# Longer peeled prologue for the expert pipeline on all engines, with block loads issued ahead of stores on the sync queue

A Trainium2 kernel in raw Bass, reviewed for correctness before it was run.

## The reference

~~~python
import numpy as np
import jax
import jax.numpy as jnp
def _softmax(x, axis=-1):
    return jax.nn.softmax(x, axis=axis)
def _gelu(x):
    return jax.nn.gelu(x, approximate=True)
def _silu(x):
    return jax.nn.silu(x)
def _sigmoid(x):
    return jax.nn.sigmoid(x)
def _layernorm(x, axis=-1, eps=1e-05):
    m = jnp.mean(x, axis=axis, keepdims=True)
    v = jnp.var(x, axis=axis, keepdims=True)
    return (x - m) / jnp.sqrt(v + eps)
def _scatter_add(tgt, idx, src, axis=0):
    return tgt.at[idx].add(src)
def _segment_sum(src, seg, n):
    return jax.ops.segment_sum(src, seg, n)
kernel_name = 'mk_macaron_d1_jaxref_r8_60652c'
def setup_inputs(seed: int=0):
    np.random.seed(seed)
    _w = jnp.asarray
    def _L0_attn_setup():
        import jax, jax.numpy as jnp
        import numpy as np
        B, S, D = (4, 256, 128)
        key = jax.random.key(seed)
        k1, k2, k3, k4 = jax.random.split(key, 4)
        x = jax.random.normal(k1, (B, S, D), dtype=jnp.float32)
        Qw = jax.random.normal(k2, (D, D), dtype=jnp.float32) / 40
        Kw = jax.random.normal(k3, (D, D), dtype=jnp.float32) / 40
        Vw = jax.random.normal(k4, (D, D), dtype=jnp.float32) / 40
        return {'x': x, 'Qw': Qw, 'Kw': Kw, 'Vw': Vw}
    _L0_attn_in = _L0_attn_setup()
    def _L0_ffn_setup():
        import jax, jax.numpy as jnp
        import numpy as np
        B, S, D, H, E = (2, 256, 128, 512, 8)
        key = jax.random.key(seed)
        k0, k1, k2, k3 = jax.random.split(key, 4)
        x = jax.random.normal(k0, (B, S, D), dtype=jnp.float32)
        router_w = jax.random.normal(k1, (E, D), dtype=jnp.float32) * 0.02
        w1 = jax.random.normal(k2, (E, D, H), dtype=jnp.float32) * 0.02
        w2 = jax.random.normal(k3, (E, H, D), dtype=jnp.float32) * 0.02
        return {'x': x, 'router_w': router_w, 'w1': w1, 'w2': w2}
    _L0_ffn_in = _L0_ffn_setup()
    _d = {'L0_attn_x': _L0_attn_in['x'], 'L0_attn_Qw': _L0_attn_in['Qw'], 'L0_attn_Kw': _L0_attn_in['Kw'], 'L0_attn_Vw': _L0_attn_in['Vw'], 'L0_ffn_router_w': _L0_ffn_in['router_w'], 'L0_ffn_w1': _L0_ffn_in['w1'], 'L0_ffn_w2': _L0_ffn_in['w2']}
    _x0 = _d['L0_attn_x']
    _d['L0_attn_x'] = jax.random.normal(jax.random.fold_in(jax.random.key(seed), 1), (4, 512, 128), dtype=_x0.dtype)
    del _x0
    return _d
def reference(L0_attn_x, L0_attn_Qw, L0_attn_Kw, L0_attn_Vw, L0_ffn_router_w, L0_ffn_w1, L0_ffn_w2):
    def _L0_attn_ref(x, Qw, Kw, Vw):
        import jax, jax.numpy as jnp
        import numpy as np
        B, S, D = (4, 256, 128)
        Q = x @ Qw
        K = x @ Kw
        V = x @ Vw
        d = x.shape[-1]
        S_len = x.shape[-2]
        mask = jnp.where(jnp.tril(jnp.ones((S_len, S_len), dtype=x.dtype)) == 0, -jnp.inf, 0.0).astype(x.dtype)
        scores = jnp.einsum('bqd,bkd->bqk', Q, K) / jnp.sqrt(jnp.asarray(d, x.dtype))
        scores = scores + mask
        attn = jax.nn.softmax(scores, axis=-1)
        return jnp.einsum('bqk,bkd->bqd', attn, V)
    def _L0_ffn_ref(x, router_w, w1, w2):
        import jax, jax.numpy as jnp
        import numpy as np
        B, S, D, H, E = (2, 256, 128, 512, 8)
        b, s, d = x.shape
        e = router_w.shape[0]
        xf = x.reshape(-1, d)
        probs = jax.nn.softmax(xf @ router_w.T, axis=-1)
        topv, topi = jax.lax.top_k(probs, 2)
        topv = topv / (topv.sum(axis=-1, keepdims=True) + 1e-09)
        cw = (jax.nn.one_hot(topi, e, dtype=xf.dtype) * topv[..., None]).sum(axis=1)
        h = jax.nn.gelu(jnp.einsum('td,edh->teh', xf, w1), approximate=False)
        y = jnp.einsum('teh,ehd->ted', h, w2)
        out = jnp.einsum('te,ted->td', cw, y)
        return out.reshape(b, s, d)
    x = L0_attn_x
    x = x + 0.5 * _L0_ffn_ref(_layernorm(x, axis=-1), L0_ffn_router_w, L0_ffn_w1, L0_ffn_w2)
    x = x + _L0_attn_ref(_layernorm(x, axis=-1), L0_attn_Qw, L0_attn_Kw, L0_attn_Vw)
    x = x + 0.5 * _L0_ffn_ref(_layernorm(x, axis=-1), L0_ffn_router_w, L0_ffn_w1, L0_ffn_w2)
    return x
_drawn_inputs = setup_inputs
def setup_inputs(seed=0):
    import zlib
    import numpy as np
    out = dict(_drawn_inputs(seed))
    spreads = {}
    factors = {'L0_attn_Qw': 8.0, 'L0_attn_Kw': 8.0}
    for name, (base, spread) in spreads.items():
        noise = np.random.default_rng([zlib.crc32(name.encode()), seed]).standard_normal(out[name].shape)
        drawn = base * np.exp(spread * noise) if base else spread * noise
        out[name] = jnp.asarray(drawn.astype(out[name].dtype))
    for name, factor in factors.items():
        out[name] = (out[name] * factor).astype(out[name].dtype)
    return out
~~~

## The kernel before

This version passed the check below.

~~~python
from contextlib import ExitStack
import concourse.bass as bass
from concourse import mybir
F32 = mybir.dt.float32
F32R = mybir.dt.float32r
BF16 = mybir.dt.bfloat16
I32 = mybir.dt.int32
ALU = mybir.AluOpType
ACT = mybir.ActivationFunctionType
AX = mybir.AxisListType.X
P = 128
D = 128
H = 512
E = 8
TOP = 2
BATCH, SEQ = 4, 512
TILES = BATCH * SEQ // P
GROUPS = 2
GT = TILES // GROUPS
HALF = GT // 2
HC = H // P
MAX_BLOCKS = (GT * P * TOP + (P - 1) * E) // P
LAG = 3
UNROLL = 4
LOOPS = (MAX_BLOCKS - LAG) // UNROLL
assert LOOPS * UNROLL + LAG == MAX_BLOCKS
LN_EPS = 1e-5
TOPK_EPS = 1e-9
SCORE_SCALE = float(D) ** -0.5
MASKED = -3.0e38
RSQRT_MAGIC = float(0x5F3759DF)
NEWTON_STEPS = 3
def macaron(nc, x, q_w, k_w, v_w, router_w, w1, w2, out):
    with ExitStack() as ctx:
        def sb(name, shape, dt=F32):
            return ctx.enter_context(nc.sbuf_tensor(name, shape, dt))
        def sem(name):
            return ctx.enter_context(nc.semaphore(name))
        slots_in = [nc.dram_tensor(f"slots_in{g}", (MAX_BLOCKS * P, D), F32).ap() for g in range(GROUPS)]
        slots_out = [nc.dram_tensor(f"slots_out{g}", (MAX_BLOCKS * P, D), F32).ap() for g in range(GROUPS)]
        w1_raw, w2_raw = sb("w1_raw", [P, E, H]), sb("w2_raw", [P, E, HC, D])
        w1_hi, w1_lo = sb("w1_hi", [P, E * H], F32R), sb("w1_lo", [P, E * H], F32R)
        w2_hi, w2_lo = sb("w2_hi", [P, E * H], F32R), sb("w2_lo", [P, E * H], F32R)
        qw, kw, vw = sb("qw", [P, D]), sb("kw", [P, D]), sb("vw", [P, D])
        router_rows, router_T = sb("router_rows", [E, D]), sb("router_T", [P, E])
        ident, ident16 = sb("ident", [P, P]), sb("ident16", [P, P], BF16)
        before16 = sb("before16", [P, P], BF16)
        ones16 = sb("ones16", [P, P], BF16)
        causal16 = sb("causal16", [P, P], BF16)
        rev_e = sb("rev_e", [P, E])
        block_floor = sb("block_floor", [P, E, GT])
        block_no = sb("block_no", [1, MAX_BLOCKS, E - 1])
        zeros = sb("zeros", [P, MAX_BLOCKS * D])
        xs = sb("xs", [P, TILES, D])
        xn = [sb(f"xn{g}", [P, GT, D]) for g in range(GROUPS)]
        stats, moments = sb("stats", [P, GT, 6]), sb("moments", [P, GT, 2])
        var_eps, rstd, newton = sb("var_eps", [P, GT]), sb("rstd", [P, GT]), sb("newton", [P, GT])
        half_bits = sb("half_bits", [P, GT], I32)
        nT = sb("nT", [P, 2, HALF * P])
        logit, shifted, expd = sb("logit", [P, GT, E]), sb("shifted", [P, GT, E]), sb("expd", [P, GT, E])
        key, logit2, work = sb("key", [P, GT, E]), sb("logit2", [P, GT, E]), sb("work", [P, GT, E])
        pick1, pick2 = sb("pick1", [P, GT, E]), sb("pick2", [P, GT, E])
        picked16 = sb("picked16", [P, GT, E], BF16)
        top, best = sb("top", [P, GT]), sb("best", [P, GT])
        prob1, prob2, den = sb("prob1", [P, GT]), sb("prob2", [P, GT]), sb("den", [P, GT])
        gate = [sb(f"gate{g}", [P, TOP, GT]) for g in range(GROUPS)]
        over = sb("over", [P, E, GT])
        n_blocks, last_block, first_block = sb("n_blocks", [P, E]), sb("last_block", [P, E]), sb("first_block", [P, E])
        slot = sb("slot", [P, GT, E])
        slot_f = sb("slot_f", [P, TOP, GT])
        slot_of = [sb(f"slot_of{g}", [P, TOP, GT], I32) for g in range(GROUPS)]
        past = sb("past", [1, MAX_BLOCKS, E - 1])
        expert_f = sb("expert_f", [1, MAX_BLOCKS])
        expert_at = [sb(f"expert_at{g}", [1, MAX_BLOCKS], I32) for g in range(GROUPS)]
        xb = [sb(f"xb{k}", [P, D]) for k in range(UNROLL)]
        xT_hi = [sb(f"xT_hi{k}", [P, P], F32R) for k in range(2)]
        xT_lo = [sb(f"xT_lo{k}", [P, P], F32R) for k in range(2)]
        act = [sb(f"act{k}", [P, H]) for k in range(2)]
        aT_hi = [sb(f"aT_hi{k}", [P, H], F32R) for k in range(2)]
        aT_lo = [sb(f"aT_lo{k}", [P, H], F32R) for k in range(2)]
        yb = [sb(f"yb{k}", [P, D]) for k in range(UNROLL)]
        y_rows = [sb(f"y_rows{g}", [P, GT, TOP, D]) for g in range(GROUPS)]
        QT, KT, V = sb("QT", [P, SEQ]), sb("KT", [P, SEQ]), sb("V", [P, HALF, D])
        probs = [sb(f"probs{k}", [P, SEQ]) for k in range(2)]
        probs_T = sb("probs_T", [P, SEQ])
        neg_max, exp_bias = sb("neg_max", [P, TILES]), sb("exp_bias", [P, TILES])
        row_sum, row_inv = sb("row_sum", [P, TILES]), sb("row_inv", [P, TILES])
        bank = [ctx.enter_context(nc.psum_tensor(f"bank{k}", [P, 512], F32)) for k in range(8)]
        xT_ps, h_ps, aT_ps, y_ps = bank[0:2], bank[2:4], bank[4:6], bank[6:8]
        nT_ps = bank[0:2]
        logit_ps, rank_ps, count_ps, router_ps = bank[2], bank[3], bank[4], bank[5]
        q_ps, k_ps, v_ps, s_ps, pT_ps, o_ps = bank[2], bank[3], bank[4], bank[5:7], bank[7], bank[0:2]
        x_in = [sem(f"x_in{g}") for g in range(GROUPS)]
        router_in, attn_w_in, w1_in, w2_in = sem("router_in"), sem("attn_w_in"), sem("w1_in"), sem("w2_in")
        consts, zeros_set, slots_zeroed = sem("consts"), sem("zeros_set"), sem("slots_zeroed")
        router_T_ps, router_T_sb = sem("router_T_ps"), sem("router_T_sb")
        w_hi_done, w_lo_done = sem("w_hi_done"), sem("w_lo_done")
        dve_step = sem("dve_step")
        normed, nT_written, nT_copied, nT_used = sem("normed"), sem("nT_written"), sem("nT_copied"), sem("nT_used")
        shifted_ready, expd_ready = sem("shifted_ready"), sem("expd_ready")
        picked_ready, ranked, routed = sem("picked_ready"), sem("ranked"), sem("routed")
        scattered = [sem(f"scattered{g}") for g in range(GROUPS)]
        gathered = [[sem(f"gathered{g}_{t}") for t in range(GT)] for g in range(GROUPS)]
        x_loaded = [sem(f"x_loaded{k}") for k in range(UNROLL)]
        y_stored = [sem(f"y_stored{k}") for k in range(UNROLL)]
        xT_ready, xhi_ready, xlo_ready = sem("xT_ready"), sem("xhi_ready"), sem("xlo_ready")
        h_ready, act_ready, aT_ready = sem("h_ready"), sem("act_ready"), sem("aT_ready")
        ahi_ready, alo_ready, y_ready, y_copied = sem("ahi_ready"), sem("alo_ready"), sem("y_ready"), sem("y_copied")
        q_written, k_written = sem("q_written"), sem("k_written")
        q_copied, k_copied, v_copied = sem("q_copied"), sem("k_copied"), sem("v_copied")
        scored, bias_ready, exped = sem("scored"), sem("bias_ready"), sem("exped")
        pT_written, pT_copied, o_written, attended = sem("pT_written"), sem("pT_copied"), sem("o_written"), sem("attended")
        combined, out_stored = sem("combined"), sem("out_stored")
        block = ctx.enter_context(nc.Block())
        NORM_OF_ROUTE = [0, 1, 3, 5]
        NORM_OF_ATTEND = [2, 4]
        def group_tiles(g):
            return range(g * GT, (g + 1) * GT)
        def nth(c, i):
            return c + UNROLL * i
        def uses(c, i):
            return c // UNROLL + 1 + i
        def run_steps(eng, p, step):
            base = p * MAX_BLOCKS
            for s in range(LAG):
                step([L for L in range(LAG + 1) if s - L >= 0], base + s, s, 0)
            with eng.Fori(0, LOOPS) as i:
                for j in range(UNROLL):
                    step(list(range(LAG + 1)), base + LAG + j, LAG + j, i)
            for s in range(MAX_BLOCKS, MAX_BLOCKS + LAG):
                step([L for L in range(LAG + 1) if s - L < MAX_BLOCKS], base + s, s, 0)
        @block.sync
        def _(sp):
            x_tiles = x.rearrange("b (t p) d -> p (b t) d", p=P)
            for g in range(GROUPS):
                for h in range(2):
                    t0 = g * GT + h * HALF
                    sp.dma_start(xs[:, t0:t0 + HALF, :], x_tiles[:, t0:t0 + HALF, :]).then_inc(x_in[g], 16)
                if g == 0:
                    sp.dma_start(router_rows[:], router_w).then_inc(router_in, 16)
            for e in range(0, E, 2):
                sp.dma_start(w1_raw[:, e:e + 2, :], w1[e:e + 2].rearrange("e d h -> d e h")).then_inc(w1_in, 16)
            for e in range(0, E, 2):
                sp.dma_start(w2_raw[:, e:e + 2], w2[e:e + 2].rearrange("e (c p) d -> p e c d", p=P)).then_inc(w2_in, 16)
            for dst, src in ((qw, q_w), (kw, k_w), (vw, v_w)):
                sp.dma_start(dst[:], src).then_inc(attn_w_in, 16)
            def load(g, b, c, i):
                k = c % UNROLL
                if c >= UNROLL:
                    sp.wait_ge(xT_ready, nth(c, i) - UNROLL + 1)
                sp.dma_start(xb[k][:], slots_in[g][bass.ds(b * P, P), :]).then_inc(x_loaded[k], 16)
            def store(g, b, c, i):
                k = c % UNROLL
                sp.wait_ge(y_copied, nth(c, i) + 1)
                sp.dma_start(slots_out[g][bass.ds(b * P, P), :], yb[k][:]).then_inc(y_stored[k], 16)
            def expert_phase(p):
                g = p % GROUPS
                base = p * MAX_BLOCKS
                sp.wait_ge(scattered[g], 16 * TOP * GT * (p // GROUPS + 1))
                for b in range(UNROLL):
                    load(g, b, base + b, 0)
                with sp.Fori(0, LOOPS - 1) as i:
                    for j in range(UNROLL):
                        store(g, j + UNROLL * i, base + j, i)
                        load(g, j + UNROLL * (i + 1), base + j + UNROLL, i)
                for b in range(UNROLL * (LOOPS - 1), MAX_BLOCKS):
                    store(g, b, base + b, 0)
                    if b + UNROLL < MAX_BLOCKS:
                        load(g, b + UNROLL, base + b + UNROLL, 0)
            for p in range(2 * GROUPS):
                expert_phase(p)
            o_tiles = out.rearrange("b (t p) d -> p (b t) d", p=P)
            for g in range(GROUPS):
                for h in range(2):
                    t0 = g * GT + h * HALF
                    sp.wait_ge(combined, (GROUPS + g) * GT + (h + 1) * HALF)
                    sp.dma_start(o_tiles[:, t0:t0 + HALF, :], xs[:, t0:t0 + HALF, :]).then_inc(out_stored, 16)
            sp.wait_ge(out_stored, 16 * 2 * GROUPS)
        @block.gpsimd
        def _(pool):
            pool.memset(zeros[:], 0.0).then_inc(zeros_set, 1)
            pool.memset(ident[:], 0.0).then_inc(consts, 1)
            pool.memset(ident16[:], 0.0).then_inc(consts, 1)
            pool.memset(before16[:], 1.0).then_inc(consts, 1)
            pool.memset(ones16[:], 1.0).then_inc(consts, 1)
            pool.memset(causal16[:], 0.0).then_inc(consts, 1)
            pool.wait_ge(consts, 5)
            for m in (ident, ident16):
                pool.affine_select(out=m[:], in_=m[:], compare_op=ALU.not_equal, fill=1.0, base=0,
                                   pattern=[[-1, P]], channel_multiplier=1).then_inc(consts, 1)
            pool.affine_select(out=before16[:], in_=before16[:], compare_op=ALU.is_gt, fill=0.0, base=0,
                               pattern=[[1, P]], channel_multiplier=-1).then_inc(consts, 1)
            pool.affine_select(out=causal16[:], in_=causal16[:], compare_op=ALU.is_ge, fill=MASKED, base=0,
                               pattern=[[-1, P]], channel_multiplier=1).then_inc(consts, 1)
            pool.iota(rev_e[:], [[-1, E]], base=E, channel_multiplier=0,
                      allow_small_or_imprecise_dtypes=True).then_inc(consts, 1)
            pool.iota(block_floor[:], [[0, E], [P, GT]], base=0, channel_multiplier=0,
                      allow_small_or_imprecise_dtypes=True).then_inc(consts, 1)
            pool.iota(block_no[:], [[1, MAX_BLOCKS], [0, E - 1]], base=0, channel_multiplier=0,
                      allow_small_or_imprecise_dtypes=True).then_inc(consts, 1)
            pool.wait_ge(zeros_set, 1)
            for g in range(GROUPS):
                pool.dma_start(slots_in[g].rearrange("(p n) d -> p (n d)", p=P), zeros[:]).then_inc(slots_zeroed, 16)
            pool.wait_ge(slots_zeroed, 16 * GROUPS)
            def scatter(r):
                g = r % GROUPS
                pool.wait_ge(routed, r + 1)
                for t in range(GT):
                    for k in range(TOP):
                        pool.indirect_dma_start(
                            slots_in[g], bass.IndirectOffsetOnAxis(ap=slot_of[g][:, k, t:t + 1], axis=0),
                            xn[g][:, t, :], None).then_inc(scattered[g], 16)
            def gather(p):
                g = p % GROUPS
                for k in range(UNROLL):
                    done = len([G for G in range((p + 1) * MAX_BLOCKS) if G % UNROLL == k])
                    pool.wait_ge(y_stored[k], 16 * done)
                for t in range(GT):
                    for k in range(TOP):
                        pool.indirect_dma_start(
                            y_rows[g][:, t, k, :], None, slots_out[g],
                            bass.IndirectOffsetOnAxis(ap=slot_of[g][:, k, t:t + 1], axis=0)
                        ).then_inc(gathered[g][t], 16)
            scatter(0)
            scatter(1)
            gather(0)
            gather(1)
            scatter(2)
            scatter(3)
            gather(2)
            gather(3)
        @block.scalar
        def _(sc):
            def copy_nT(n, h):
                idx = 2 * n + h
                sc.wait_ge(nT_written, idx + 1)
                if idx >= 2:
                    sc.wait_ge(nT_used, idx - 1)
                nc.scalar.copy(nT[:, h, :], nT_ps[h][:]).then_inc(nT_copied, 1)
            def route(r):
                for h in range(2):
                    copy_nT(NORM_OF_ROUTE[r], h)
                sc.wait_ge(shifted_ready, r + 1)
                nc.scalar.activation(expd[:], shifted[:], ACT.Exp).then_inc(expd_ready, 1)
            def split_weights():
                for src, dst, arrived in ((w1_raw[:].rearrange("p e h -> p (e h)"), w1_hi, w1_in),
                                          (w2_raw[:].rearrange("p e c d -> p (e c d)"), w2_hi, w2_in)):
                    sc.wait_ge(arrived, 16 * E // 2)
                    for q in range(4):
                        part = slice(q * E * H // 4, (q + 1) * E * H // 4)
                        nc.scalar.copy(dst[:, part], src[:, part]).then_inc(w_hi_done, 1)
            def expert_step(stages, c, b, i):
                if 1 in stages:
                    G, k = nth(c - 1, i), (c - 1) % 2
                    sc.wait_ge(h_ready, G + 1)
                    if c - 1 >= 2:
                        sc.wait_ge(aT_ready, G - 1)
                    nc.scalar.activation(act[k][:], h_ps[k][:], ACT.Gelu).then_inc(act_ready, 1)
                if 2 in stages:
                    G, k = nth(c - 2, i), (c - 2) % 2
                    sc.wait_ge(aT_ready, G + 1)
                    if c - 2 >= 2:
                        sc.wait_ge(y_ready, G - 1)
                    nc.scalar.copy(aT_hi[k][:], aT_ps[k][:]).then_inc(ahi_ready, 1)
            def attend(a):
                for h in range(2):
                    copy_nT(NORM_OF_ATTEND[a], h)
                for h in range(2):
                    B = 2 * a + h
                    sc.wait_ge(q_written, B + 1)
                    if B:
                        sc.wait_ge(scored, HALF * B)
                    nc.scalar.copy(QT[:], q_ps[:]).then_inc(q_copied, 1)
                    sc.wait_ge(nT_used, 2 * NORM_OF_ATTEND[a] + h + 1)
                    if B:
                        sc.wait_ge(o_written, HALF * B)
                    nc.scalar.copy(V[:].rearrange("p t d -> p (t d)"), v_ps[:]).then_inc(v_copied, 1)
                    def soften(i):
                        Q, w = HALF * B + i, (i + 1) * P
                        sc.wait_ge(bias_ready, Q + 1)
                        if Q >= 2:
                            sc.wait_ge(pT_written, Q - 1)
                        nc.scalar.activation(probs[Q % 2][:, 0:w], s_ps[Q % 2][:, 0:w], ACT.Exp,
                                             bias=exp_bias[:, Q:Q + 1], scale=SCORE_SCALE,
                                             accum_out=row_sum[:, Q:Q + 1]).then_inc(exped, 1)
                    def copy_pT(i):
                        Q, w = HALF * B + i, (i + 1) * P
                        sc.wait_ge(pT_written, Q + 1)
                        if Q:
                            sc.wait_ge(o_written, Q)
                        nc.scalar.copy(probs_T[:, 0:w], pT_ps[:, 0:w]).then_inc(pT_copied, 1)
                    soften(0)
                    for i in range(HALF):
                        if i + 1 < HALF:
                            soften(i + 1)
                        copy_pT(i)
            sc.wait_ge(router_T_ps, 1)
            nc.scalar.copy(router_T[:], router_ps[:, 0:E]).then_inc(router_T_sb, 1)
            route(0)
            route(1)
            split_weights()
            run_steps(sc, 0, expert_step)
            run_steps(sc, 1, expert_step)
            attend(0)
            route(2)
            attend(1)
            route(3)
            run_steps(sc, 2, expert_step)
            run_steps(sc, 3, expert_step)
        @block.vector
        def _(dve):
            v = nc.vector
            steps = [0]
            def then(ins):
                ins.then_inc(dve_step, 1)
                steps[0] += 1
                dve.wait_ge(dve_step, steps[0])
                return ins
            def normalise(n, g):
                t0 = g * GT
                for t in range(GT):
                    last = v.bn_stats(stats[:, t, :], xs[:, t0 + t, :])
                then(last)
                for t in range(GT):
                    last = v.bn_aggr(moments[:, t, :], stats[:, t, :])
                then(last)
                then(v.tensor_scalar(var_eps[:], moments[:, :, 1], LN_EPS, None, ALU.add))
                then(v.tensor_scalar(half_bits[:], var_eps[:].bitcast(I32), 1, None, ALU.logical_shift_right))
                then(v.tensor_scalar(rstd[:].bitcast(I32), half_bits[:], -1.0, RSQRT_MAGIC, ALU.mult, ALU.add))
                for _ in range(NEWTON_STEPS):
                    then(v.tensor_tensor(newton[:], rstd[:], rstd[:], ALU.mult))
                    then(v.scalar_tensor_tensor(newton[:], newton[:], -0.5, var_eps[:], ALU.mult, ALU.mult))
                    then(v.scalar_tensor_tensor(rstd[:], newton[:], 1.5, rstd[:], ALU.add, ALU.mult))
                for t in range(GT):
                    v.tensor_scalar(xn[g][:, t, :], xs[:, t0 + t, :], moments[:, t, 0:1], rstd[:, t:t + 1],
                                    ALU.subtract, ALU.mult).then_inc(normed, 1)
            def per_tile(a):
                return a[:].unsqueeze(2).to_broadcast([P, GT, E])
            def pick(scores, chosen):
                then(v.tensor_reduce(top[:], scores[:], AX, ALU.max))
                then(v.tensor_tensor(key[:], scores[:], per_tile(top), ALU.is_equal))
                then(v.tensor_tensor(key[:], key[:], rev_e[:].unsqueeze(1).to_broadcast([P, GT, E]), ALU.mult))
                then(v.tensor_reduce(best[:], key[:], AX, ALU.max))
                then(v.tensor_tensor(chosen[:], key[:], per_tile(best), ALU.is_equal))
            def route(r):
                g, n = r % GROUPS, NORM_OF_ROUTE[r]
                normalise(n, g)
                dve.wait_ge(nT_used, 2 * n + 2)
                then(v.tensor_copy(logit[:], logit_ps[:, 0:GT * E].rearrange("p (t e) -> p t e", e=E)))
                then(v.tensor_reduce(top[:], logit[:], AX, ALU.max))
                v.tensor_tensor(shifted[:], logit[:], per_tile(top), ALU.subtract).then_inc(shifted_ready, 1)
                dve.wait_ge(shifted_ready, r + 1)
                pick(logit, pick1)
                then(v.scalar_tensor_tensor(logit2[:], pick1[:], MASKED, logit[:], ALU.mult, ALU.add))
                pick(logit2, pick2)
                v.tensor_tensor(picked16[:], pick1[:], pick2[:], ALU.add).then_inc(picked_ready, 1)
                dve.wait_ge(expd_ready, r + 1)
                then(v.tensor_reduce(den[:], expd[:], AX, ALU.add))
                then(v.reciprocal(prob1[:], den[:]))
                then(v.tensor_tensor(work[:], expd[:], pick2[:], ALU.mult))
                then(v.tensor_reduce(prob2[:], work[:], AX, ALU.add))
                then(v.tensor_tensor(prob2[:], prob2[:], prob1[:], ALU.mult))
                then(v.scalar_tensor_tensor(den[:], prob1[:], TOPK_EPS, prob2[:], ALU.add, ALU.add))
                then(v.reciprocal(den[:], den[:]))
                then(v.scalar_tensor_tensor(gate[g][:, 0, :], prob1[:], 0.5, den[:], ALU.mult, ALU.mult))
                then(v.scalar_tensor_tensor(gate[g][:, 1, :], prob2[:], 0.5, den[:], ALU.mult, ALU.mult))
                dve.wait_ge(ranked, r + 1)
                then(v.tensor_tensor(over[:], count_ps[:, 0:E].unsqueeze(2).to_broadcast([P, E, GT]),
                                     block_floor[:], ALU.is_gt))
                then(v.tensor_reduce(n_blocks[:], over[:], AX, ALU.add))
                then(v.tensor_tensor_scan(last_block[:], n_blocks[:], n_blocks[:], 0.0, ALU.add, ALU.bypass))
                then(v.tensor_tensor(first_block[:], last_block[:], n_blocks[:], ALU.subtract))
                then(v.scalar_tensor_tensor(
                    slot[:], first_block[:].unsqueeze(1).to_broadcast([P, GT, E]), float(P),
                    rank_ps[:, 0:GT * E].rearrange("p (t e) -> p t e", e=E), ALU.mult, ALU.add))
                for k, chosen in enumerate((pick1, pick2)):
                    then(v.tensor_tensor(work[:], slot[:], chosen[:], ALU.mult))
                    then(v.tensor_reduce(slot_f[:, k, :], work[:], AX, ALU.add))
                then(v.tensor_copy(slot_of[g][:], slot_f[:]))
                then(v.tensor_tensor(past[:], block_no[:],
                                     last_block[0:1, 0:E - 1].unsqueeze(1).to_broadcast([1, MAX_BLOCKS, E - 1]),
                                     ALU.is_ge))
                then(v.tensor_reduce(expert_f[:], past[:], AX, ALU.add))
                v.tensor_scalar(expert_at[g][:], expert_f[:], float(H), None, ALU.mult).then_inc(routed, 1)
            def split_weights():
                part_no = 0
                for src, hi, lo in ((w1_raw[:].rearrange("p e h -> p (e h)"), w1_hi, w1_lo),
                                    (w2_raw[:].rearrange("p e c d -> p (e c d)"), w2_hi, w2_lo)):
                    for q in range(4):
                        part = slice(q * E * H // 4, (q + 1) * E * H // 4)
                        part_no += 1
                        dve.wait_ge(w_hi_done, part_no)
                        v.tensor_tensor(lo[:, part], src[:, part], hi[:, part].bitcast(F32),
                                        ALU.subtract).then_inc(w_lo_done, 1)
            def expert_step(stages, c, b, i):
                if 0 in stages:
                    G, k = nth(c, i), c % 2
                    dve.wait_ge(xT_ready, G + 1)
                    if c >= 2:
                        dve.wait_ge(h_ready, G - 1)
                    v.tensor_copy(xT_hi[k][:], xT_ps[k][:, 0:P]).then_inc(xhi_ready, 1)
                    dve.wait_ge(xhi_ready, G + 1)
                    v.tensor_tensor(xT_lo[k][:], xT_ps[k][:, 0:P], xT_hi[k][:].bitcast(F32),
                                    ALU.subtract).then_inc(xlo_ready, 1)
                if 2 in stages:
                    G, k = nth(c - 2, i), (c - 2) % 2
                    dve.wait_ge(ahi_ready, G + 1)
                    if c - 2 >= 2:
                        dve.wait_ge(y_ready, G - 1)
                    v.tensor_tensor(aT_lo[k][:], aT_ps[k][:], aT_hi[k][:].bitcast(F32),
                                    ALU.subtract).then_inc(alo_ready, 1)
                if 3 in stages:
                    c3 = c - 3
                    G, k = nth(c3, i), c3 % UNROLL
                    dve.wait_ge(y_ready, G + 1)
                    if c3 >= UNROLL:
                        dve.wait_ge(y_stored[k], 16 * (uses(c3, i) - 1))
                    v.tensor_copy(yb[k][:], y_ps[c3 % 2][:, 0:D]).then_inc(y_copied, 1)
            def combine(p):
                g = p % GROUPS
                for t in range(GT):
                    tile = xs[:, g * GT + t, :]
                    dve.wait_ge(gathered[g][t], 16 * TOP * (p // GROUPS + 1))
                    then(v.scalar_tensor_tensor(tile, y_rows[g][:, t, 0, :], gate[g][:, 0, t:t + 1], tile,
                                                ALU.mult, ALU.add))
                    v.scalar_tensor_tensor(tile, y_rows[g][:, t, 1, :], gate[g][:, 1, t:t + 1], tile,
                                           ALU.mult, ALU.add).then_inc(combined, 1)
                dve.wait_ge(combined, (p + 1) * GT)
            def attend(a):
                normalise(NORM_OF_ATTEND[a], a)
                for h in range(2):
                    B = 2 * a + h
                    dve.wait_ge(k_written, B + 1)
                    if B:
                        dve.wait_ge(scored, HALF * B)
                    v.tensor_copy(KT[:], k_ps[:]).then_inc(k_copied, 1)
                    def maxima(i):
                        Q, w = HALF * B + i, (i + 1) * P
                        dve.wait_ge(scored, Q + 1)
                        then(v.reduce_max(neg_max[:, Q:Q + 1], s_ps[Q % 2][:, 0:w], AX, negate=True))
                        v.tensor_scalar(exp_bias[:, Q:Q + 1], neg_max[:, Q:Q + 1], SCORE_SCALE, None,
                                        ALU.mult).then_inc(bias_ready, 1)
                    def finish(i):
                        Q = HALF * B + i
                        dve.wait_ge(exped, Q + 1)
                        then(v.reciprocal(row_inv[:, Q:Q + 1], row_sum[:, Q:Q + 1]))
                        dve.wait_ge(o_written, Q + 1)
                        v.scalar_tensor_tensor(xs[:, Q, :], o_ps[Q % 2][:, 0:D], row_inv[:, Q:Q + 1],
                                               xs[:, Q, :], ALU.mult, ALU.add).then_inc(attended, 1)
                    maxima(0)
                    for i in range(HALF):
                        if i + 1 < HALF:
                            maxima(i + 1)
                        finish(i)
                dve.wait_ge(attended, GT * (a + 1))
            dve.wait_ge(consts, 12)
            dve.wait_ge(x_in[0], 32)
            route(0)
            dve.wait_ge(x_in[1], 32)
            route(1)
            split_weights()
            run_steps(dve, 0, expert_step)
            run_steps(dve, 1, expert_step)
            dve.wait_ge(scattered[0], 16 * TOP * GT)
            combine(0)
            attend(0)
            route(2)
            dve.wait_ge(scattered[1], 16 * TOP * GT)
            combine(1)
            attend(1)
            route(3)
            run_steps(dve, 2, expert_step)
            run_steps(dve, 3, expert_step)
            combine(2)
            combine(3)
        @block.tensor
        def _(pe):
            def transpose_normed(n, g):
                for h in range(2):
                    idx = 2 * n + h
                    if idx >= 2:
                        pe.wait_ge(nT_copied, idx - 1)
                    for t in range(HALF):
                        pe.wait_ge(normed, n * GT + h * HALF + t + 1)
                        mm = nc.tensor.transpose(nT_ps[h][:, t * P:(t + 1) * P], xn[g][:, h * HALF + t, :], ident[:])
                    mm.then_inc(nT_written, 1)
            def route(r):
                g, n = r % GROUPS, NORM_OF_ROUTE[r]
                transpose_normed(n, g)
                if r:
                    pe.wait_ge(routed, r)
                for h in range(2):
                    pe.wait_ge(nT_copied, 2 * n + h + 1)
                    for t in range(HALF):
                        c = (h * HALF + t) * E
                        mm = nc.tensor.matmul(logit_ps[:, c:c + E], nT[:, h, t * P:(t + 1) * P], router_T[:],
                                              start=True, stop=True)
                    mm.then_inc(nT_used, 1)
                pe.wait_ge(picked_ready, r + 1)
                flat = picked16[:].rearrange("p t e -> p (t e)")
                nc.tensor.matmul(rank_ps[:, 0:GT * E], before16[:], flat, start=True, stop=True,
                                 skip_group_check=True)
                for k in range(1, GT):
                    nc.tensor.matmul(rank_ps[:, k * E:GT * E], ones16[:], flat[:, 0:(GT - k) * E],
                                     start=False, stop=True, skip_group_check=True)
                for t in range(GT):
                    mm = nc.tensor.matmul(count_ps[:, 0:E], ones16[:], picked16[:, t, :], start=(t == 0), stop=(t == GT - 1))
                mm.then_inc(ranked, 1)
            def expert_phase(p):
                g = p % GROUPS
                def expert_of(b, i):
                    return pe.value_load(expert_at[g][0:1, bass.ds(b + UNROLL * i, 1)],
                                         min_val=0, max_val=(E - 1) * H)
                def step(stages, c, s, i):
                    if 0 in stages:
                        G, k = nth(c, i), c % 2
                        pe.wait_ge(x_loaded[c % UNROLL], 16 * uses(c, i))
                        if c >= 2:
                            pe.wait_ge(xlo_ready, G - 1)
                        nc.tensor.transpose(xT_ps[k][:, 0:P], xb[c % UNROLL][:], ident[:]).then_inc(xT_ready, 1)
                    if 1 in stages:
                        c1 = c - 1
                        G, k = nth(c1, i), c1 % 2
                        at = expert_of(s - 1, i)
                        pe.wait_ge(xlo_ready, G + 1)
                        if c1 >= 2:
                            pe.wait_ge(act_ready, G - 1)
                        hi, lo = w1_hi[:, bass.ds(at, H)], w1_lo[:, bass.ds(at, H)]
                        nc.tensor.matmul(h_ps[k][:], xT_hi[k][:], hi, start=True, stop=False)
                        nc.tensor.matmul(h_ps[k][:], xT_hi[k][:], lo, start=False, stop=False)
                        nc.tensor.matmul(h_ps[k][:], xT_lo[k][:], hi, start=False, stop=True).then_inc(h_ready, 1)
                    if 2 in stages:
                        c2 = c - 2
                        G, k = nth(c2, i), c2 % 2
                        pe.wait_ge(act_ready, G + 1)
                        if c2 >= 2:
                            pe.wait_ge(alo_ready, G - 1)
                        for q in range(HC):
                            mm = nc.tensor.transpose(aT_ps[k][:, q * P:(q + 1) * P], act[k][:, q * P:(q + 1) * P], ident[:])
                        mm.then_inc(aT_ready, 1)
                    if 3 in stages:
                        c3 = c - 3
                        G, k = nth(c3, i), c3 % 2
                        at = expert_of(s - 3, i)
                        pe.wait_ge(alo_ready, G + 1)
                        if c3 >= 2:
                            pe.wait_ge(y_copied, G - 1)
                        for q in range(HC):
                            part = slice(q * P, (q + 1) * P)
                            hi, lo = w2_hi[:, bass.ds(at + q * P, D)], w2_lo[:, bass.ds(at + q * P, D)]
                            nc.tensor.matmul(y_ps[k][:, 0:D], aT_hi[k][:, part], hi, start=(q == 0), stop=False)
                            nc.tensor.matmul(y_ps[k][:, 0:D], aT_hi[k][:, part], lo, start=False, stop=False)
                            mm = nc.tensor.matmul(y_ps[k][:, 0:D], aT_lo[k][:, part], hi, start=False, stop=(q == HC - 1))
                        mm.then_inc(y_ready, 1)
                run_steps(pe, p, step)
            def attend(a):
                n = NORM_OF_ATTEND[a]
                transpose_normed(n, a)
                pe.wait_ge(nT_copied, 2 * n + 2)
                for h in range(2):
                    B = 2 * a + h
                    if B:
                        pe.wait_ge(v_copied, B)
                        pe.wait_ge(k_copied, B)
                    nc.tensor.matmul(q_ps[:], qw[:], nT[:, h, :], start=True, stop=True).then_inc(q_written, 1)
                    nc.tensor.matmul(k_ps[:], kw[:], nT[:, h, :], start=True, stop=True).then_inc(k_written, 1)
                    for t in range(HALF):
                        mm = nc.tensor.matmul(v_ps[:, t * D:(t + 1) * D], nT[:, h, t * P:(t + 1) * P], vw[:],
                                              start=True, stop=True)
                    mm.then_inc(nT_used, 1)
                    def score(i):
                        Q, w = HALF * B + i, (i + 1) * P
                        if Q >= 2:
                            pe.wait_ge(exped, Q - 1)
                        nc.tensor.matmul(s_ps[Q % 2][:, 0:w], QT[:, i * P:(i + 1) * P], KT[:, 0:w], start=True, stop=True,
                                         skip_group_check=True)
                        nc.tensor.matmul(s_ps[Q % 2][:, i * P:w], ident16[:], causal16[:], start=False, stop=True,
                                         skip_group_check=True).then_inc(scored, 1)
                    def mix(i):
                        Q = HALF * B + i
                        pe.wait_ge(exped, Q + 1)
                        if Q:
                            pe.wait_ge(pT_copied, Q)
                        for j in range(i + 1):
                            mm = nc.tensor.transpose(pT_ps[:, j * P:(j + 1) * P], probs[Q % 2][:, j * P:(j + 1) * P], ident[:])
                        mm.then_inc(pT_written, 1)
                        pe.wait_ge(pT_copied, Q + 1)
                        pe.wait_ge(v_copied, B + 1)
                        if Q >= 2:
                            pe.wait_ge(attended, Q - 1)
                        for j in range(i + 1):
                            mm = nc.tensor.matmul(o_ps[Q % 2][:, 0:D], probs_T[:, j * P:(j + 1) * P], V[:, j, :],
                                                  start=(j == 0), stop=(j == i))
                        mm.then_inc(o_written, 1)
                    pe.wait_ge(q_copied, B + 1)
                    pe.wait_ge(k_copied, B + 1)
                    score(0)
                    for i in range(HALF):
                        if i + 1 < HALF:
                            score(i + 1)
                        mix(i)
            pe.wait_ge(consts, 12)
            pe.wait_ge(router_in, 16)
            nc.tensor.transpose(router_ps[:, 0:E], router_rows[:], ident[0:E, 0:E]).then_inc(router_T_ps, 1)
            pe.wait_ge(router_T_sb, 1)
            route(0)
            route(1)
            pe.wait_ge(routed, 2)
            pe.wait_ge(w_lo_done, 8)
            expert_phase(0)
            expert_phase(1)
            pe.wait_ge(y_copied, 2 * MAX_BLOCKS)
            pe.wait_ge(attn_w_in, 48)
            attend(0)
            pe.wait_ge(attended, GT)
            route(2)
            pe.wait_ge(routed, 3)
            attend(1)
            pe.wait_ge(attended, 2 * GT)
            route(3)
            pe.wait_ge(routed, 4)
            expert_phase(2)
            expert_phase(3)
_INS = ['L0_attn_x', 'L0_attn_Qw', 'L0_attn_Kw', 'L0_attn_Vw', 'L0_ffn_router_w', 'L0_ffn_w1', 'L0_ffn_w2']
def kernel(**inputs):
    import numpy as _np
    import concourse.bacc as _bacc
    from concourse import mybir as _mybir
    from concourse.bass_utils import run_bass_kernel_spmd as _run
    nc = _bacc.Bacc("TRN2", target_bir_lowering=False, num_devices=1)
    arrays, args = {}, []
    for name in _INS:
        a = _np.ascontiguousarray(inputs[name])
        arrays[f"in_{name}"] = a
        args.append(nc.dram_tensor(f"in_{name}", a.shape, _mybir.dt.from_np(a.dtype), kind="ExternalInput").ap())
    out = nc.dram_tensor("out", inputs['L0_attn_x'].shape, _mybir.dt.float32, kind="ExternalOutput").ap()
    macaron(nc, *args, out)
    r = _run(nc, [arrays], core_ids=[0])
    return r.results[0]["out"]
~~~

## The change

The expert phase streams 23 token blocks through a four-stage pipeline, and the sync engine loads and stores one block per step. The change peels seven steps (`HEAD = LAG + UNROLL`) before the rolled loop, so every reuse guard decided at trace time is already in force inside the loop. The sync engine now walks the same step numbering as the compute engines. At each step it prefetches the block four ahead first and then stores the block three behind, so the load of block b + 4 no longer queues behind the store of block b that waits for its result.

~~~diff
--- before.py
+++ after.py
@@ -21,10 +21,11 @@
 HC = H // P
 MAX_BLOCKS = (GT * P * TOP + (P - 1) * E) // P
 LAG = 3
 UNROLL = 4
-LOOPS = (MAX_BLOCKS - LAG) // UNROLL
-assert LOOPS * UNROLL + LAG == MAX_BLOCKS
+HEAD = LAG + UNROLL
+LOOPS = (MAX_BLOCKS - HEAD) // UNROLL
+assert LOOPS * UNROLL + HEAD == MAX_BLOCKS
 LN_EPS = 1e-5
 TOPK_EPS = 1e-9
 SCORE_SCALE = float(D) ** -0.5
 MASKED = -3.0e38
@@ -121,13 +122,13 @@
         def uses(c, i):
             return c // UNROLL + 1 + i
         def run_steps(eng, p, step):
             base = p * MAX_BLOCKS
-            for s in range(LAG):
-                step([L for L in range(LAG + 1) if s - L >= 0], base + s, s, 0)
+            for s in range(HEAD):
+                step([L for L in range(LAG + 1) if s >= L], base + s, s, 0)
             with eng.Fori(0, LOOPS) as i:
                 for j in range(UNROLL):
-                    step(list(range(LAG + 1)), base + LAG + j, LAG + j, i)
+                    step(list(range(LAG + 1)), base + HEAD + j, HEAD + j, i)
             for s in range(MAX_BLOCKS, MAX_BLOCKS + LAG):
                 step([L for L in range(LAG + 1) if s - L < MAX_BLOCKS], base + s, s, 0)
         @block.sync
         def _(sp):
@@ -158,16 +159,20 @@
                 base = p * MAX_BLOCKS
                 sp.wait_ge(scattered[g], 16 * TOP * GT * (p // GROUPS + 1))
                 for b in range(UNROLL):
                     load(g, b, base + b, 0)
+                def step(b, i):
+                    if b + UNROLL < MAX_BLOCKS:
+                        load(g, b + UNROLL + UNROLL * i, base + b + UNROLL, i)
+                    if b >= LAG:
+                        store(g, b - LAG + UNROLL * i, base + b - LAG, i)
+                for b in range(HEAD):
+                    step(b, 0)
                 with sp.Fori(0, LOOPS - 1) as i:
                     for j in range(UNROLL):
-                        store(g, j + UNROLL * i, base + j, i)
-                        load(g, j + UNROLL * (i + 1), base + j + UNROLL, i)
-                for b in range(UNROLL * (LOOPS - 1), MAX_BLOCKS):
-                    store(g, b, base + b, 0)
-                    if b + UNROLL < MAX_BLOCKS:
-                        load(g, b + UNROLL, base + b + UNROLL, 0)
+                        step(HEAD + j, i)
+                for b in range(HEAD + UNROLL * (LOOPS - 1), MAX_BLOCKS + LAG):
+                    step(b, 0)
             for p in range(2 * GROUPS):
                 expert_phase(p)
             o_tiles = out.rearrange("b (t p) d -> p (b t) d", p=P)
             for g in range(GROUPS):
~~~

## The check

The check is the build for the chip, then a run in the instruction-level simulator with its race detector on. The run must end, and the outputs must be finite and agree with the reference within bounds. The ways it can end:

A. it passes
B. a data race: two accesses to the same memory (SBUF, PSUM or DRAM) that nothing orders, a PSUM bank conflict among them
C. a semaphore race: a wait that different increments can meet, or an increment or clear that is not ordered with a wait and can change what the wait sees
D. deadlock or hang: instructions wait on each other for ever, whether the build finds the cycle, the simulator stops, or the run times out
E. NaN or inf turns up in an output or on the way
F. wrong values: finite, but they differ from the reference by more than the check allows
G. a read of memory that was never written or still holds another tile's data, or an access out of bounds
H. the build refuses the kernel: no space, an operand or instruction that the hardware rules do not allow, or a check of the builder such as low-precision accumulation
I. the chip stops the program with an error

## The review, before the run

**Sizes.** `GT` = 8, so `MAX_BLOCKS` = (2048 + 1016) // 128 = 23. `HEAD` = 7 and `LOOPS` = 4, and 4·4 + 7 = 23 satisfies the assert.

**Step coverage in `run_steps`.** The head covers s = 0..6. The loop covers 7 + j + 4i = 7..22 and the drain covers 23..25. Each stage L therefore sees blocks 0..22 once. `nth` and `uses` agree with the true block number, because adding 4i preserves both c % 2 and c % 4.

**Sync coverage.** The initial loads are 0..3. Head steps 0..6 load 4..10 and store 0..3. The loop has `LOOPS - 1` = 3 trips: loads 11 + j + 4i = 11..22 and stores 4 + j + 4i = 4..15. The tail starts at 7 + 12 = 19, where `b + UNROLL < MAX_BLOCKS` is false, and it stores 16..22. All 23 loads and 23 stores occur once. The highest dynamic load row is 22·128 + 128 = 2944, exactly the tensor's size. PE's `expert_of(s - 1, i)` reaches 21 in the loop and 22 in the drain, inside 23.

**`yb[k]`, the place deserving least trust.** DVE writes it and the store DMA reads it. In the old order, store b was issued before load b+4 on one queue. Now load b+7 precedes store b, so any ordering that came from the queue is gone. The explicit guard must carry it: `dve.wait_ge(y_stored[k], 16 * (uses(c3, i) - 1))` under `if c3 >= UNROLL`.

In the loop, c3 = base + 4 + j, so the guard is emitted even for p = 0. In the old loop c3 was j for p = 0, and the guard was dropped. In the p = 0 head, c3 = 0..3 is the first use of each buffer and needs no wait. The awaited value is 16·(G // 4), exactly the earlier stores on that slot.

**Other trace-time guards.** `c >= 2`, `c - 1 >= 2`, `c2 >= 2` and `c3 >= 2` are all true inside the loop, where the smallest c3 is 4. In the head they match the real block number. This covers `xT_ps`, `h_ps`, `aT_ps`, `y_ps` and their SBUF copies.

**`xb[k]`.** Load c waits on `xT_ready` ≥ c − 3, which is the transpose of block c − 4. Only the first four loads skip it.

**Semaphores with several DMAs.** Load c + 4 follows transpose c, which followed `x_loaded[k]` for c. Store c + 4 follows `y_copied` for c + 4, which followed `y_stored[k]` for c. One DMA per slot semaphore is in flight. Gather counts stay an exact prefix: block 23 on slot 3 cannot store before the five phase-0 stores on that slot land.

**Deadlock.** Sync step b waits for transpose b, then for the copy of y block b − 3. PE step s needs load s, issued at sync step s − 4. DVE step s needs store s − 7, also issued at sync step s − 4 after load s, whose wait is transpose s − 4. Every edge points to an earlier step or, within a step, from sync to DVE or PE, from DVE to ACT or PE, or from ACT to PE, and PE waits only for earlier steps.

At a phase change, sync finishes its stores and waits on `scattered[g]`. Pool issues scatter 1 before gather 0, and scatters 2 and 3 need only compute and completed gathers. No cycle appears.

**DRAM reuse.** Phase 2 stores into `slots_out[0]` follow scatter 2. That follows `routed` 3, which follows combine 0 waiting on `gathered`. Phase 3 has the same chain, and the change does not touch it.

**Build.** The head adds eight `value_load` calls per phase, each with a short life. The loop bodies keep the same number of dynamic DMAs, and the compute engines' phase-0 bodies only gain a few register waits of a form already there, so neither operand forms nor register pressure changes in kind.

**Numerics and uninitialised reads.** The arithmetic is unchanged. `slots_in` is still zeroed before the scatters, and every `slots_out` block is stored before its gather.

Chances: A 93%, B 2%, C 1%, D 1%, E 0.3%, F 0.7%, G 0.5%, H 1%, I 0.5%.
Forecast: A

## The result

The version passed the check.

## An earlier try

An earlier version of this change failed with a data race:

~~~text
RaceCondition: Single-core race (core 0)
WRITE(yb0) without proper synchronization with prior op READ(yb0) that updates y_stored0 to 16, but this WRITE only waited on y_stored0 >= 0. The prior op is SDMA packets on HWDGE queue of SP (qSPDynamicHW) engines 0,1,2,3,4,5,6,7,8,9,10,11,12,13,14,15 (#24 on engine 0).
Prior Instruction I-107 :  SP DMACopy out=[dt.float32@slots_out0_set:R[SP_tmp_105][[128, 128], [1, 128]], R64[SP_bcreg1_lo:SP_bcreg1_hi]] in=[dt.float32@yb0_set:[[128, 128], [1, 128]], R64[SP_bcreg1_lo:SP_bcreg1_hi]] queue=qSPDynamicHW mode=Copy oob_is_err=True cce_op=AluOpType.bypass single_packet=False ant_dge_precooked=True  update:S[y_stored0]+=16
Current Instruction I-1747 : DVE TensorCopy wait:S[y_ready]>=R[DVE_tmp_1744] out=[dt.float32@yb0_set:[[128, 128], [1, 128]]] in=[dt.float32@bank6_set:[[512, 128], [1, 128]]]  update:S[y_copied]++1
~~~

From that version to this one:

~~~diff
--- before.py
+++ after.py
@@ -22,8 +22,9 @@
 MAX_BLOCKS = (GT * P * TOP + (P - 1) * E) // P
 LAG = 3
 UNROLL = 4
-LOOPS = (MAX_BLOCKS - LAG) // UNROLL
-assert LOOPS * UNROLL + LAG == MAX_BLOCKS
+HEAD = LAG + UNROLL
+LOOPS = (MAX_BLOCKS - HEAD) // UNROLL
+assert LOOPS * UNROLL + HEAD == MAX_BLOCKS
 LN_EPS = 1e-5
 TOPK_EPS = 1e-9
 SCORE_SCALE = float(D) ** -0.5
@@ -122,11 +123,11 @@
             return c // UNROLL + 1 + i
         def run_steps(eng, p, step):
             base = p * MAX_BLOCKS
-            for s in range(LAG):
-                step([L for L in range(LAG + 1) if s - L >= 0], base + s, s, 0)
+            for s in range(HEAD):
+                step([L for L in range(LAG + 1) if s >= L], base + s, s, 0)
             with eng.Fori(0, LOOPS) as i:
                 for j in range(UNROLL):
-                    step(list(range(LAG + 1)), base + LAG + j, LAG + j, i)
+                    step(list(range(LAG + 1)), base + HEAD + j, HEAD + j, i)
             for s in range(MAX_BLOCKS, MAX_BLOCKS + LAG):
                 step([L for L in range(LAG + 1) if s - L < MAX_BLOCKS], base + s, s, 0)
         @block.sync
@@ -164,12 +165,12 @@
                         load(g, b + UNROLL + UNROLL * i, base + b + UNROLL, i)
                     if b >= LAG:
                         store(g, b - LAG + UNROLL * i, base + b - LAG, i)
-                for b in range(LAG):
+                for b in range(HEAD):
                     step(b, 0)
                 with sp.Fori(0, LOOPS - 1) as i:
                     for j in range(UNROLL):
-                        step(LAG + j, i)
-                for b in range(LAG + UNROLL * (LOOPS - 1), MAX_BLOCKS + LAG):
+                        step(HEAD + j, i)
+                for b in range(HEAD + UNROLL * (LOOPS - 1), MAX_BLOCKS + LAG):
                     step(b, 0)
             for p in range(2 * GROUPS):
                 expert_phase(p)
~~~

## Which parts matter

Each of these was run through the same check:

- the change without its part at lines 125 to 129 (from `for s in range(LAG):`) of the kernel before: failed with a data race ("RaceCondition: Single-core race (core 0) / WRITE(yb0) without proper synchronization with prior op READ(yb0) that updates y_stored0 to 16, but this WRITE only waited on y_stored0 >= 0. The prior op is SDMA packets on HWDGE queue of SP (qSPDynamicHW) engines 0,1,2,3,4,5,6,7,8,9,10,11,12,13,14,15 (#24 on engine 0). / Prior Instruction I-82 :  SP DMACopy wait:S[y_copied]>=1 out=[dt.float32@slots_out0_set:[[128, 128], [1, 128]]] in=[dt.float32@yb0_set:[[128, 128], [1, 128]]] queue=qSPDynamicHW mode=Copy oob_is_err=True cce_op=AluOpType.bypass single_packet=F")
- the change without its part at lines 162 to 169 (from `with sp.Fori(0, LOOPS - 1) as i:`) of the kernel before: passed the check

## Why

The riskiest buffer is `yb[k]`. DVE writes it, a store DMA reads it, and block b + 4 writes it again after block b's store. Under `if c3 >= UNROLL:` the line `dve.wait_ge(y_stored[k], 16 * (uses(c3, i) - 1))` orders the second write after the read.

Python evaluates that `if` once, when the loop body is traced. It does not see the trip number `i`. With a head of `LAG` steps, phase 0 traces the body with c3 = 0 + 3 + j − 3 = j, so c3 is 0 to 3. The guard is then missing from every trip, including the trips that write blocks 4 and up. With `HEAD = LAG + UNROLL`, the smallest c3 in the body is 4, so the wait is emitted for all four positions. For block 4 it asks for 16·(4 // 4 + 1 − 1) = 16, which is store 0 complete. Blocks 0 to 3 sit in the head and need no wait. In later phases `base` is at least 23, so the guard was always present there.

The earlier try decides this. It had the new sync order, a head of `LAG`, and full step coverage (3 + 5·4 = 23). It failed on `yb0`: "this WRITE only waited on y_stored0 >= 0". The prior store takes the semaphore to 16, so it is store 0, which is j = 0 in trip 0 of that version's sync loop. The write of block 0 precedes that store through `y_copied`. The racing write into `yb0` is therefore a later trip of the same DVE position, and block 4 in trip 1 is the first of these.

The kernel before lacked the same guard in its phase-0 loop body and passed. Its sync loop issued `store(g, j + UNROLL * i, base + j, i)` and then the load of block b + 4. The copy of block b + 4 depends on that load through `x_loaded`. The Trainium skill, page "DMA: Bandwidth & Descriptors", says that when a later descriptor on one queue of one engine completes, an earlier one has finished reading. It also says that 128-partition transfers use 16 engines. Completion of load b + 4 thus implied that store b had read `yb`. That the race detector follows this rule is inferred from the pass; no message states it.

The new sync `step` issues load b + 4 at step b and store b at step b + 3. The load now comes first, so its completion says nothing about the store. The reorder removed the implicit ordering, and the longer head supplies the explicit one.

The part runs agree. With the old sync loop and the new head, the check passed. That variant still moves every block: stores 0..11 and loads 4..15 in the loop, the rest in the tail. With the new sync loop and the old `run_steps`, it raced on `yb0` again. There the prior store carries `wait:S[y_copied]>=1`, which is the peeled store of block 0.

That last variant is not a clean one-factor run. `LOOPS` stays at 4, so the old head would cover steps 0..2, 3..18 and 23..25 and skip 19..22. The earlier try is the cleaner comparison: it covers every step, though its sync peel and `LOOPS` differ from the final version as well.

Other guards were also missing from the old phase-0 body: those on c − 2 at j = 0, and `c3 >= 2` at j = 0 and 1. For PE's `aT_ps` and `y_ps` guards, other waits appear to imply the order. The previous step's `alo_ready` wait covers `aT_ps`, and the `alo_ready` wait in the same stage covers `y_ps`, because the DVE instruction that meets it comes after the earlier copy in DVE program order. The evidence does not settle whether any of these would have been reported after `yb0` (not run), nor whether the new order is faster.

## On a chip

No run on a chip is shown, so timing and any gain from the earlier loads are open. The `yb` guard waits for full multiples of 16, which the DMA skill page gives as the only count meaning that all of a transfer is done. How closely the chip's Gelu and Exp tables match the reference is also open, since no run shown measures it.

## The review in hindsight

The forecast was right. The deciding step was seeing that the two edits belong together: "Now load b+7 precedes store b, so any ordering that came from the queue is gone", followed by "In the old loop c3 was j for p = 0, and the guard was dropped". The earlier try and the part run on `run_steps` both fail at exactly that buffer, which the review named as least trusted.

Two things were left thin. The review noted that store b was issued before load b+4 on one queue, but did not say how that ordered the reuse of `yb`. The completion of that load, which the copy of block b + 4 depends on, appears to be the link that let the kernel before pass without the guard. The review also said that the other trace-time guards are now true inside the loop, but not that several of them were false in the old phase-0 body. That would have shown how much the old loop relied on indirect ordering. Neither gap affected the result.

## What to carry to other kernels

When a rolled loop is traced once, evaluate each Python `if` around a wait with the first trip's numbers, because that answer holds for every trip. Peel enough steps that the guard is already true when the body is traced. When DMAs on one queue are reordered, look for buffers whose reuse was ordered only by a later DMA's completion, and check that an explicit semaphore wait now covers each of them.
